# A change to a kernel

A Trainium2 kernel in raw Bass for eight cores. Each change is traced through the code before it is run; then its result is given, and at the end why.

## The inputs

From the reference program:

~~~python
kernel_name = 'mk_sandwich_d1_jaxref_1024_46088b'
def setup_inputs(seed: int = 0):
    np.random.seed(seed)
    _w = jnp.asarray
    def _L0_attn_setup():
        import jax, jax.numpy as jnp
        import numpy as np
        HIDDEN = 1024
        N_HEADS = 16
        HEAD_DIM = HIDDEN // N_HEADS
        WINDOW = 256
        HALF_W = WINDOW // 2
        GLOBAL_TOKENS = (0,)
        def _longformer_mask(seq_len: int) -> jnp.ndarray:
            idx = jnp.arange(seq_len)
            mask = jnp.abs(idx[:, None] - idx[None, :]) <= HALF_W
            for g in GLOBAL_TOKENS:
                if 0 <= g < seq_len:
                    mask = mask.at[g, :].set(True)
                    mask = mask.at[:, g].set(True)
            return mask
        key = jax.random.key(seed)
        ks = jax.random.split(key, 5)
        B, S = (1, 4096)
        scale = 0.02
        return {'x': jax.random.normal(ks[0], (B, S, HIDDEN), dtype=jnp.float32), 'Wq': jax.random.normal(ks[1], (HIDDEN, HIDDEN), dtype=jnp.float32) * scale, 'Wk': jax.random.normal(ks[2], (HIDDEN, HIDDEN), dtype=jnp.float32) * scale, 'Wv': jax.random.normal(ks[3], (HIDDEN, HIDDEN), dtype=jnp.float32) * scale, 'Wo': jax.random.normal(ks[4], (HIDDEN, HIDDEN), dtype=jnp.float32) * scale}
    _L0_attn_in = _L0_attn_setup()
    def _L0_ffn_setup():
        import jax, jax.numpy as jnp
        import numpy as np
        HIDDEN = 1024
        INNER = 4096
        def _weight_quant(w):
            scale = 1.0 / jnp.clip(jnp.mean(jnp.abs(w)), 1e-05)
            wq = jnp.clip(jnp.round(w * scale), -1.0, 1.0) / scale
            return w + jax.lax.stop_gradient(wq - w)
        def _act_quant(x):
            scale = 127.0 / jnp.clip(jnp.max(jnp.abs(x), axis=-1, keepdims=True), 1e-05)
            xq = jnp.clip(jnp.round(x * scale), -128.0, 127.0) / scale
            return x + jax.lax.stop_gradient(xq - x)
        def _bitlinear(x, w):
            return jnp.einsum('bsi,oi->bso', _act_quant(x), _weight_quant(w))
        key = jax.random.key(seed)
        k0, k1, k2, k3 = jax.random.split(key, 4)
        x = jax.random.normal(k0, (4, 2048, HIDDEN), dtype=jnp.float32)
        w_gate = jax.random.normal(k1, (INNER, HIDDEN), dtype=jnp.float32) / np.sqrt(HIDDEN)
        w_up = jax.random.normal(k2, (INNER, HIDDEN), dtype=jnp.float32) / np.sqrt(HIDDEN)
        w_down = jax.random.normal(k3, (HIDDEN, INNER), dtype=jnp.float32) / np.sqrt(INNER)
        return {'x': x, 'w_gate': w_gate, 'w_up': w_up, 'w_down': w_down}
    _L0_ffn_in = _L0_ffn_setup()
    _d = {
        "L0_attn_x": _L0_attn_in["x"],
        "L0_attn_Wq": _L0_attn_in["Wq"],
        "L0_attn_Wk": _L0_attn_in["Wk"],
        "L0_attn_Wv": _L0_attn_in["Wv"],
        "L0_attn_Wo": _L0_attn_in["Wo"],
        "L0_ffn_w_gate": _L0_ffn_in["w_gate"],
        "L0_ffn_w_up": _L0_ffn_in["w_up"],
        "L0_ffn_w_down": _L0_ffn_in["w_down"],
    }
    _x0 = _d["L0_attn_x"]
    _d["L0_attn_x"] = jax.random.normal(jax.random.fold_in(jax.random.key(seed), 1), (32, 2048, 1024), dtype=_x0.dtype)
    del _x0
    return _d
~~~

## The kernel

This version passes the check below. Parts that the changes do not touch are left out, as marked.

~~~python
import numpy as np
from contextlib import ExitStack
import concourse.bass as bass
import concourse.mybir as mybir
from concourse.bass_utils import run_bass_kernel_spmd
F32 = mybir.dt.float32
BF16 = mybir.dt.bfloat16
FP16 = mybir.dt.float16
FP8 = mybir.dt.float8e4
I32 = mybir.dt.int32
AF = mybir.ActivationFunctionType
ALU = mybir.AluOpType
AX = mybir.AxisListType
NCORES = 8
NSEQ = 4
S = 2048
NT = 16
NTILE = NSEQ * NT
H = 1024
HC = 8
NH = 16
INNER = 4096
IC = 32
ICB = 8
EPS = 1e-5
NW = 3
EXPOFF = -12.0
MAGIC = 1536.0
MAGIC23 = 12582912.0
FFN_DIMS = [(H, INNER), (H, INNER), (INNER, H)]
ATT = 5
FIRST = -5
LAST = NTILE + ATT + 1
VP = 132
VW = 8 * VP
def key_tiles(T):
    t = T % NT
    return [(c, T + c - 1) for c in range(3) if 0 <= t + c - 1 < NT]
def is_tile(i):
    return 0 <= i < NTILE
# ... lines 41 to 65 left out
class Plan:
# ... lines 67 to 73 left out
        for key in self.job_at:
# ... lines 75 to 79 left out
    def take(self, *key):
        self.fill[key] = self.n
        self.n += 1
    def unit(self, p, u):
        T = p - ATT
# ... lines 85 to 113 left out
def dma_slot(name, k, slots):
    return name + str((k - 1) % slots), 16 * ((k - 1) // slots + 1)
def k_col(i):
    return 512 * (i // 4 % 3) + 128 * (i % 4)
def q_col(i):
    return 512 * (i // 4 % 2) + 128 * (i % 4)
def bank(h, n):
    return h.work[n % NW]
def tensor_a(t_, h):
    sem, fill = h.sem, h.plan.fill
    seen = set()
    def take(n):
        if n >= NW:
            t_.wait_ge(sem["empty" + str(n % NW)], n // NW)
    def evicted(key):
        if key not in seen:
            seen.add(key)
            n = fill[key]
            t_.wait_ge(sem["empty" + str(n % NW)], n // NW + 1)
    def scores(T, u):
        U = 4 * T + u
# ... lines 135 to 142 left out
        order = [(2 * pr + e, c) for pr in range(2) for c in tiles for e in range(2)]
# ... lines 144 to 152 left out
    def values(T, u):
        U = 4 * T + u
# ... lines 155 to 157 left out
        for _, i in key_tiles(T):
# ... lines 159 to 165 left out
        A = h.A[U % 2]
# ... lines 167 to 180 left out
    def flip(key, src):
        n = fill[key]
        take(n)
        for j in range(4):
            mm = t_.matmul(bank(h, n)[:, 128 * j:128 * (j + 1)],
                           src[:, 128 * j:128 * (j + 1)], h.Ib[:], start=True, stop=True)
        mm.then_inc(sem["fill"], 1)
    def mini_scores(T):
        n = fill["q0s", T]
        t_.wait_ge(sem["q0bd"], T // NT + 1)
        take(n)
        for hc in range(HC):
            kc = 1536 * hc + k_col(T)
            mm = t_.matmul(bank(h, n)[:, 0:16], h.KT[:, kc:kc + 128],
                           h.Q0bd[:, 16 * hc:16 * (hc + 1)],
                           start=(hc == 0), stop=(hc == HC - 1))
        mm.then_inc(sem["fill"], 1)
    def mini_values(T):
        n = fill["q0a", T]
        evicted(("q0s", T))
        take(n)
        for hc in range(HC):
            o = VW * (T % 8) + VP * hc + 2
            t_.matmul(bank(h, n)[:, 2 * hc:2 * hc + 2], h.Vt[:, o:o + 128],
                      h.Aq0[:, 2 * hc:2 * hc + 2], start=True, stop=True)
        t_.matmul(bank(h, n)[:, 16:32], h.onesb[:], h.Aq0[:], start=True,
                  stop=True).then_inc(sem["fill"], 1)
    t_.wait_ge(sem["consts"], 1)
    for p in range(FIRST, LAST + 1):
        T = p - ATT
# ... lines 211 to 305 left out
def vector_a(v, h):
    sem, fill = h.sem, h.plan.fill
    step = 0
    def then(instr):
        nonlocal step
        step += 1
        instr.then_inc(sem["v_step"], 1)
        v.wait_ge(sem["v_step"], step)
    def filled(key):
        n = fill[key]
        v.wait_ge(sem["fill"], n + 1)
        return bank(h, n), sem["empty" + str(n % NW)]
    def stats_x(j):
        q = h.statsA[j % 2]
        ld, val = dma_slot("xld", j + 1, 3)
        v.wait_ge(sem[ld], val)
        v.bn_stats(q[:, 0:6], h.xt[j % 3][:, 0:512])
        then(v.bn_stats(q[:, 6:12], h.xt[j % 3][:, 512:1024]))
        v.bn_aggr(q[:, 12:14], q[:, 0:12]).then_inc(sem["var1"], 1)
    def norm_x(j):
        q = h.statsA[j % 2]
        v.wait_ge(sem["rstd1"], j + 1)
        if j >= 2:
            v.wait_ge(sem["fill"], fill["x", j - 2, 1] + 1)
        v.tensor_scalar(h.xh[j % 2][:], h.xt[j % 3][:], q[:, 12:13], q[:, 15:16],
                        ALU.subtract, ALU.mult).then_inc(sem["xhat"], 1)
    def stats_o(k, key, rows, pj, q):
        for g in range(2):
            n = fill["wo", key, g]
            v.wait_ge(sem["empty" + str(n % NW)], n // NW + 1)
        v.bn_stats(q[0:rows, 0:6], pj[0:rows, 0:512])
        then(v.bn_stats(q[0:rows, 6:12], pj[0:rows, 512:1024]))
        v.bn_aggr(q[0:rows, 12:14], q[0:rows, 0:12]).then_inc(sem["var2"], 1)
    def norm_o(k, rows, pj, q):
        v.wait_ge(sem["rstd2"], k + 1)
        v.tensor_scalar(pj[0:rows, :], pj[0:rows, :], q[0:rows, 12:13], q[0:rows, 15:16],
                        ALU.subtract, ALU.mult).then_inc(sem["y"], 1)
    def mask(T, u):
        U = 4 * T + u
# ... lines 345 to 355 left out
    def norm_av(T, u):
        U = 4 * T + u
        v.wait_ge(sem["valued"], U + 1)
        av = h.AV[:, 0:260].rearrange("p (a b) -> p a b", b=130)
        rc = h.rec[U % 2].rearrange("p (a e) -> p a e", e=2)
        then(v.reciprocal(rc, av[:, :, 0:130:129]))
        v.tensor_tensor(
            h.AO[:, 256 * u:256 * (u + 1)].rearrange("p (a e d) -> p a e d", e=2, d=64),
            av[:, :, 1:129].rearrange("p a (e d) -> p a e d", d=64),
            rc.unsqueeze(3).broadcast_to([128, 2, 2, 64]), ALU.mult,
        ).then_inc(sem["normed"], 1)
    def first_rows(s):
        for e in range(2):
            n = fill["qk", 4 * s, 15]
            v.wait_ge(sem["empty" + str(n % NW)], n // NW + 1)
            if s > 0:
                v.wait_ge(sem["fill"], fill["q0s", NT * s - 1] + 1)
            r = slice(64 * e, 64 * (e + 1))
            q0 = q_col(NT * s)
            cp = v.tensor_copy(h.Q0bd[r, e:e + 127:18], h.QT[r, q0:q0 + 7 * 1024 + 1:1024])
        cp.then_inc(sem["q0bd"], 1)
# ... lines 377 to 394 left out
        ps, empty = filled(("q0a", T))
# ... lines 396 to 410 left out
    for p in range(FIRST, LAST + 1):
        T = p - ATT
        for u in range(4):
# ... lines 414 to 430 left out
            if u >= 2 and is_tile(p + 4):
                j, g = p + 4, u - 2
                ps, empty = filled(("x", j, g))
                v.tensor_copy(
                    h.xhT[j // 4 % 2].rearrange("p (kc i c) -> p kc i c", i=4, c=128)[
                        :, 4 * g:4 * g + 4, j % 4, :],
                    ps.rearrange("p (j c) -> p j c", c=128)).then_inc(empty, 1)
            if u == 2 and is_tile(p + 5):
                norm_x(p + 5)
# ... lines 440 to 451 left out
            if u < 2 and is_tile(p):
                ps, empty = filled(("v", p, u))
                o = VW * (p % 8) + VP * 4 * u
                v.tensor_copy(
                    h.Vt[:, o:o + 4 * VP].rearrange("p (a b) -> p a b", b=VP)[:, :, 2:130],
                    ps.rearrange("p (a b) -> p a b", b=128)).then_inc(empty, 1)
            if u == 3 and p in h.plan.means:
                mi = h.plan.means[p]
# ... lines 460 to 468 left out
def scalar_a(s_, h):
    sem, fill = h.sem, h.plan.fill
    step = 0
    def rstd(q, rows, var, k, done):
        nonlocal step
        s_.wait_ge(sem[var], k + 1)
        step += 1
        s_.activation(q[0:rows, 14:15], q[0:rows, 13:14], AF.Ln,
                      bias=h.c_eps[0:rows, :]).then_inc(sem["s_step"], 1)
        s_.wait_ge(sem["s_step"], step)
        s_.activation(q[0:rows, 15:16], q[0:rows, 14:15], AF.Exp,
                      scale=-0.5).then_inc(sem[done], 1)
    def exps(T, u):
        U = 4 * T + u
        s_.wait_ge(sem["scored"], U + 1)
        a = h.A[U % 2].rearrange("p (e c) -> p e c", e=2)
        ps = h.S.rearrange("p (e c) -> p e c", e=2)[:, :, 0:768]
        if T % NT in (0, NT - 1):
            c = 128 if T % NT == 0 else 0
            a = a.rearrange("p e (h c) -> p e h c", h=2)[:, :, :, c:c + 256]
            ps = ps.rearrange("p e (h c) -> p e h c", h=2)[:, :, :, c:c + 256]
        s_.activation(a, ps, AF.Exp, bias=h.cm12[:]).then_inc(sem["exped"], 1)
    def evict_o(key, k, g, rows, pj):
        n = fill["wo", key, g]
        s_.wait_ge(sem["fill"], n + 1)
        if k >= 2:
            s_.wait_ge(sem["x1"], k - 1)
        s_.activation(pj[0:rows, 512 * g:512 * (g + 1)], bank(h, n)[0:rows, :], AF.Identity,
                      bias=h.czero[0:rows, :]).then_inc(sem["empty" + str(n % NW)], 1)
    s_.wait_ge(sem["consts"], 1)
    for p in range(FIRST, LAST + 1):
        T = p - ATT
        for u in range(4):
            if is_tile(T):
                exps(T, u)
            if u == 0 and is_tile(T) and T % NT >= 2:
                n = fill["s0", T]
                s_.wait_ge(sem["fill"], n + 1)
                s_.activation(h.A0[T % 2][:], bank(h, n)[:, 0:128], AF.Exp,
                              bias=h.cm12[:]).then_inc(sem["empty" + str(n % NW)], 1)
            if u == 2 and is_tile(T):
                n = fill["q0s", T]
                s_.wait_ge(sem["fill"], n + 1)
                s_.activation(h.Aq0[:], bank(h, n)[:, 0:16], AF.Exp,
                              bias=h.cm12[:]).then_inc(sem["empty" + str(n % NW)], 1)
            if u == 0 and is_tile(T - 2):
                rstd(h.statsB[T % 2], 128, "var2", T - 2, "rstd2")
            if u == 1 and is_tile(p + 5):
                rstd(h.statsA[(p + 5) % 2], 128, "var1", p + 5, "rstd1")
            if is_tile(p):
# ... lines 519 to 521 left out
                if c < 8:
                    o = 1536 * c + 512 * (m % 3)
                    s_.activation(h.KT[:, o:o + 512], bank(h, n)[:], AF.Identity,
                                  bias=h.czero[:]).then_inc(sem["empty" + str(n % NW)], 1)
                else:
                    o = 1024 * (c - 8) + 512 * (m % 2)
                    s_.activation(h.QT[:, o:o + 512], bank(h, n)[:], AF.Identity, scale=0.125,
                                  bias=h.czero[:]).then_inc(sem["empty" + str(n % NW)], 1)
            if (p, u) in h.plan.jobs:
                kind, mi, ti = h.plan.jobs[p, u]
# ... lines 532 to 534 left out
                if kind == "abs":
                    s_.wait_ge(sem[ld], val)
                    s_.activation(w[:], w[:], AF.Abs, accum_out=h.sabs[mi][:, ti:ti + 1]
                                  ).then_inc(sem["abs"], 1)
                else:
                    r = h.plan.terns[p, u]
                    s_.wait_ge(sem["rounded"], r + 1)
                    if r >= 2:
                        st, val = dma_slot("wtst", r - 1, 2)
                        s_.wait_ge(sem[st], val)
                    s_.activation(h.wt8[r % 2][:], w[:], AF.Sign, bias=h.cmagic[:],
                                  saturate=False).then_inc(sem["tern"], 1)
# ... lines 547 to 553 left out
def sync_a(q, h):
    sem, plan = h.sem, h.plan
    n_abs = n_tern = 0
    def load_x(j):
        if j >= 3:
            q.wait_ge(sem["xhat"], j - 2)
        ld, _ = dma_slot("xld", j + 1, 3)
        q.dma_start(out=h.xt[j % 3][:],
                    in_=h.xflat[128 * j:128 * (j + 1), :]).then_inc(sem[ld], 16)
    def load_w(k):
        kind, mi, ti = plan.jobs[plan.job_at[k]]
        rows, _ = FFN_DIMS[mi]
        r, cc = ti % (rows // 128), ti // (rows // 128)
        ld, _ = dma_slot("wld", k + 1, 3)
        q.dma_start(out=h.wld[k % 3][:],
                    in_=(h.wg, h.wu, h.wd)[mi][128 * r:128 * (r + 1),
                                               1024 * cc:1024 * (cc + 1)],
                    ).then_inc(sem[ld], 16)
    load_x(0)
    load_x(1)
    for p in range(FIRST, LAST + 1):
        T = p - ATT
# ... lines 576 to 620 left out
def gpsimd_a(g, h):
    sem, plan = h.sem, h.plan
    step = 0
    def done(instr):
        nonlocal step
        step += 1
        instr.then_inc(sem["g_step"], 1)
        g.wait_ge(sem["g_step"], step)
    for w, src, ld in ((h.wkT, h.wk, "wkld"), (h.wvT, h.wv, "wvld"), (h.wqT, h.wq, "wqld"),
                       (h.woT, h.wo, "wold")):
        for hf in range(2):
            g.dma_start(
                out=w.rearrange("p (kc o) -> p kc o", o=H)[:, :, 512 * hf:512 * (hf + 1)],
                in_=src[:, 512 * hf:512 * (hf + 1)].rearrange("(kc p) o -> p kc o", p=128),
            ).then_inc(sem[ld + str(hf)], 16)
    for buf, val in ((h.Ib, 1.0), (h.I16, 1.0)):
        done(g.memset(buf[:], val))
        done(g.affine_select(buf[:], buf[:], [[-1, 128]], ALU.is_equal, 0.0,
                             channel_multiplier=1))
    for buf, val in ((h.onesf32, 1.0), (h.onesb, 1.0), (h.b1536, MAGIC), (h.cm12, EXPOFF),
                     (h.cm1536, -MAGIC), (h.c_eps, EPS), (h.czero, 0.0), (h.cmagic, -MAGIC23),
                     (h.K0bd, 0.0), (h.Q0bd, 0.0), (h.Vt, 1.0), (h.row0, 0.0),
                     (h.mask, 1.0), (h.blocks, 1.0)):
        done(g.memset(buf[:], val))
# ... lines 645 to 656 left out
    for p in range(FIRST, LAST + 1):
        T = p - ATT
        for u in range(4):
            if (p, u) in plan.jobs and plan.jobs[p, u][0] == "tern":
# ... lines 661 to 663 left out
                g.wait_ge(sem["wscale"], mi + 1)
                g.wait_ge(sem[ld], val)
                w = h.wld[k % 3]
                g.tensor_scalar(w[:], w[:], h.wsb[mi][:], MAGIC23, ALU.mult,
                                ALU.add).then_inc(sem["rounded"], 1)
            if u == 1 and is_tile(T - 2):
                k = T - 2
                ld, val = dma_slot("xrld", k + 1, 2)
                g.wait_ge(sem[ld], val)
                g.wait_ge(sem["y"], k + 1)
                if k >= 2:
                    st, val = dma_slot("x1st", k - 1, 2)
                    g.wait_ge(sem[st], val)
                g.tensor_tensor(h.x1s[k % 2][:], h.xr[k % 2][:], h.pj[k % 2][:],
                                ALU.add).then_inc(sem["x1"], 1)
        if T == NTILE + 1:
            g.wait_ge(sem["xr0ld"], 16)
            g.wait_ge(sem["y"], NTILE + 1)
            g.tensor_tensor(h.x10[:], h.xr0[:], h.pj0[:], ALU.add).then_inc(sem["x1"], 1)
NBLK = NTILE * ICB
LAG_T = 9
LAG_D = 10
def flip_order():
    order = [("x", 0, 0), ("x", 0, 1)]
    for b in range(NBLK + LAG_T):
        t, icb = b // ICB, b % ICB
        if icb == 5 and t + 1 < NTILE:
            order += [("x", t + 1, 0), ("x", t + 1, 1)]
        if b >= LAG_T:
            order += [("h", b - LAG_T)]
    return {key: u for u, key in enumerate(order)}
def attention_done(e, h):
    sem, plan = h.sem, h.plan
    e.wait_ge(sem["fill"], plan.n)
    for b in range(NW):
        e.wait_ge(sem["empty" + str(b)], (plan.n - b + NW - 1) // NW)
    e.wait_ge(sem["normed"], 4 * NTILE)
    e.wait_ge(sem["x1"], NTILE + 1)
    for slot in range(2):
        e.wait_ge(sem["x1st" + str(slot)], 16 * (NTILE // 2 + (1 if slot == 0 else 0)))
    for slot in range(2):
        e.wait_ge(sem["wtst" + str(slot)], 16 * 48)
def tensor_b(t_, h):
    sem, ps = h.sem, h.psum
    use = flip_order()
    attention_done(t_, h)
    def flip(key, src):
        u = use[key]
        if u >= 2:
            t_.wait_ge(sem["flip_e"], u - 1)
        for j in range(4):
            mm = t_.matmul(ps["PB"][:, 512 * (u % 2) + 128 * j:512 * (u % 2) + 128 * (j + 1)],
                           src[:, 128 * j:128 * (j + 1)], h.I16[:], start=True, stop=True)
        mm.then_inc(sem["flip_f"], 1)
    def flip_x(t):
        for grp in range(2):
            t_.wait_ge(sem["uact"], 2 * t + grp + 1)
            flip(("x", t, grp), h.uact[t % 2][:, 512 * grp:512 * (grp + 1)])
    flip_x(0)
    for b in range(NBLK + LAG_D):
        t, icb = b // ICB, b % ICB
        if b < NBLK:
            if icb == 0:
                t_.wait_ge(sem["flip_e"], use["x", t, 1] + 1)
            if t == 0:
                t_.wait_ge(sem["wguld" + str(icb)], 32)
            if b >= 2:
                t_.wait_ge(sem["silu"], b - 1)
            for kc in range(HC):
                mm = t_.matmul(h.gate_ps[b % 2], h.xqT[t % 2][:, 128 * kc:128 * (kc + 1)],
                               h.wg_sb[:, INNER * kc + 512 * icb:INNER * kc + 512 * (icb + 1)],
                               start=(kc == 0), stop=(kc == HC - 1))
            mm.then_inc(sem["gate_f"], 1)
            if b >= 2:
                t_.wait_ge(sem["hprod"], b - 1)
            for kc in range(HC):
                mm = t_.matmul(h.up_ps[b % 2], h.xqT[t % 2][:, 128 * kc:128 * (kc + 1)],
                               h.wu_sb[:, INNER * kc + 512 * icb:INNER * kc + 512 * (icb + 1)],
                               start=(kc == 0), stop=(kc == HC - 1))
            mm.then_inc(sem["up_f"], 1)
            if icb == 5 and t + 1 < NTILE:
                flip_x(t + 1)
        if LAG_T <= b < NBLK + LAG_T:
            c = b - LAG_T
            ct, ck = c // ICB, c % ICB
            t_.wait_ge(sem["uh"], 4 * ct + ck // 2 + 1)
            flip(("h", c), h.uh[ct % 2][:, 512 * ck:512 * (ck + 1)])
        if b >= LAG_D:
            c = b - LAG_D
            ct, ck = c // ICB, c % ICB
            t_.wait_ge(sem["flip_e"], use["h", c] + 1)
            if ck == 0 and ct > 0:
                t_.wait_ge(sem["down_e"], ct)
            if ct == 0:
                t_.wait_ge(sem["wdld" + str(ck)], 16)
            for j in range(4):
                ic = 4 * ck + j
                for hf in range(2):
                    mm = t_.matmul(
                        ps["PA"][:, 512 * hf:512 * (hf + 1)],
                        h.hqT[c % 4][:, 128 * j:128 * (j + 1)],
                        h.wd_sb[:, H * ic + 512 * hf:H * ic + 512 * (hf + 1)],
                        start=(ic == 0), stop=(ic == IC - 1))
            if ck == ICB - 1:
                mm.then_inc(sem["down_f"], 1)
def vector_b(v, h):
    sem, ps = h.sem, h.psum
    attention_done(v, h)
    step = h.v_step_a
    def then(instr):
        nonlocal step
        step += 1
        instr.then_inc(sem["v_step"], 1)
        v.wait_ge(sem["v_step"], step)
    def rsqrt(q, a, y):
        v.tensor_scalar(q[:, y + 1:y + 2], q[:, a:a + 1], EPS, -0.5, ALU.add, ALU.mult)
        then(v.tensor_scalar(q[:, y + 2:y + 3], q[:, a:a + 1], EPS, None, ALU.add))
        then(v.tensor_scalar(q[:, y + 3:y + 4].bitcast(I32), q[:, y + 2:y + 3].bitcast(I32),
                             1, None, ALU.logical_shift_right))
        then(v.tensor_scalar(q[:, y:y + 1].bitcast(I32), q[:, y + 3:y + 4].bitcast(I32),
                             -1.0, 1597463007.0, ALU.mult, ALU.add))
        for it in range(3):
            then(v.tensor_scalar(q[:, y + 4:y + 5], q[:, y:y + 1], q[:, y:y + 1],
                                 q[:, y + 1:y + 2], ALU.mult, ALU.mult))
            then(v.tensor_scalar(q[:, y:y + 1], q[:, y + 4:y + 5], 1.5, q[:, y:y + 1],
                                 ALU.add, ALU.mult))
    def stats(t):
        q = h.statsC[t % 4]
        ld, val = dma_slot("x1ld", t + 1, 6)
        v.wait_ge(sem[ld], val)
        xs = h.x1t[t % 6]
        v.bn_stats(q[:, 32:38], xs[:, 0:512])
        v.bn_stats(q[:, 38:44], xs[:, 512:1024])
        v.reduce_max(q[:, 2:3], xs[:], AX.X)
        then(v.tensor_reduce(q[:, 3:4], xs[:], AX.X, ALU.min))
        then(v.bn_aggr(q[:, 0:2], q[:, 32:44]))
        v.tensor_tensor(q[:, 4:5], q[:, 2:3], q[:, 0:1], ALU.subtract)
        then(v.tensor_tensor(q[:, 5:6], q[:, 0:1], q[:, 3:4], ALU.subtract))
        then(v.tensor_tensor(q[:, 5:6], q[:, 4:5], q[:, 5:6], ALU.max))
    def quant(t):
# ... lines 804 to 813 left out
        then(v.tensor_scalar(q[:, 14:15], q[:, 14:15], MAGIC, None, ALU.add))
        for hf in range(2):
            c = slice(512 * hf, 512 * (hf + 1))
            v.tensor_scalar(h.uact[t % 2][:, c], h.x1t[t % 6][:, c], q[:, 13:14],
                            q[:, 14:15], ALU.mult, ALU.add).then_inc(sem["uact"], 1)
    def scales_h(t):
        q = h.statsC[t % 4]
        v.wait_ge(sem["hmax"], ICB * (t + 1))
        then(v.tensor_reduce(q[:, 21:22], h.hpart[t % 2][:], AX.X, ALU.max))
        then(v.tensor_scalar(q[:, 21:22], q[:, 21:22], 1e-5, None, ALU.max))
        then(v.reciprocal(q[:, 22:23], q[:, 21:22]))
        v.tensor_scalar(q[:, 20:21], q[:, 21:22], 1.0 / 127.0, h.dqb[2][:], ALU.mult,
                        ALU.mult)
        v.tensor_scalar(q[:, 19:20], q[:, 22:23], 127.0, None,
                        ALU.mult).then_inc(sem["hscale"], 1)
    def out_norm(t):
        q = h.statsC[t % 4]
        d = h.d_sb[t % 2]
        v.wait_ge(sem["down_e"], t + 1)
        v.bn_stats(q[:, 44:50], d[:, 0:512])
        then(v.bn_stats(q[:, 50:56], d[:, 512:1024]))
        then(v.bn_aggr(q[:, 24:26], q[:, 44:56]))
        rsqrt(q, 25, 26)
        if t >= 2:
            so, val = dma_slot("outst", t - 1, 2)
            v.wait_ge(sem[so], val)
        then(v.tensor_scalar(d[:], d[:], q[:, 24:25], q[:, 26:27], ALU.subtract, ALU.mult))
        v.tensor_tensor(h.out_sb[t % 2][:], h.x1t[t % 6][:], d[:],
                        ALU.add).then_inc(sem["out"], 1)
    stats(0)
    quant(0)
    for t in range(NTILE):
        q = h.statsC[t % 4]
        for icb in range(ICB):
            b = ICB * t + icb
            c = slice(512 * icb, 512 * (icb + 1))
            v.wait_ge(sem["silu"], b + 1)
            v.wait_ge(sem["up_f"], b + 1)
            if t >= 2 and icb == 0:
                v.wait_ge(sem["uh"], 4 * (t - 1))
            v.scalar_tensor_tensor(h.Hb[t % 2][:, c], h.gs_sb[b % 2][:], q[:, 18:19],
                                   h.up_ps[b % 2], ALU.mult,
                                   ALU.mult).then_inc(sem["hprod"], 1)
            v.wait_ge(sem["hprod"], b + 1)
            v.tensor_reduce(h.hpart[t % 2][:, icb:icb + 1], h.Hb[t % 2][:, c], AX.X,
                            ALU.max, apply_absolute_value=True).then_inc(sem["hmax"], 1)
            if icb == 1 and t + 1 < NTILE:
                stats(t + 1)
            if icb == 2 and t + 1 < NTILE:
                quant(t + 1)
            if icb == 4 and t >= 2:
                out_norm(t - 2)
        scales_h(t)
    out_norm(NTILE - 2)
    out_norm(NTILE - 1)
def scalar_b(s_, h):
    sem, ps = h.sem, h.psum
    use = flip_order()
    attention_done(s_, h)
    def evict_x(t):
        for grp in range(2):
            u = use["x", t, grp]
            s_.wait_ge(sem["flip_f"], u + 1)
            s_.activation(h.xqT[t % 2][:, 512 * grp:512 * (grp + 1)],
                          ps["PB"][:, 512 * (u % 2):512 * (u % 2) + 512], AF.Identity,
                          bias=h.cm1536[:]).then_inc(sem["flip_e"], 1)
    def round_h(t, part):
        if part == 0:
            s_.wait_ge(sem["hscale"], t + 1)
        c = slice(1024 * part, 1024 * (part + 1))
        s_.activation(h.uh[t % 2][:, c], h.Hb[t % 2][:, c], AF.Identity,
                      scale=h.statsC[t % 4][:, 19:20],
                      bias=h.b1536[:]).then_inc(sem["uh"], 1)
    evict_x(0)
    for b in range(NBLK + LAG_D + 1):
        t, icb = b // ICB, b % ICB
        if b > LAG_D and (b - LAG_D) % ICB == 0:
            dt = (b - LAG_D) // ICB - 1
            s_.wait_ge(sem["down_f"], dt + 1)
            if dt >= 2:
                s_.wait_ge(sem["out"], dt - 1)
            s_.activation(h.d_sb[dt % 2][:], ps["PA"][:], AF.Identity,
                          scale=h.statsC[dt % 4][:, 20:21],
                          bias=h.czero[:]).then_inc(sem["down_e"], 1)
        if b < NBLK:
            s_.wait_ge(sem["gate_f"], b + 1)
            if icb == 0:
                s_.wait_ge(sem["uact"], 2 * (t + 1))
            if b >= 2:
                s_.wait_ge(sem["hprod"], b - 1)
            s_.activation(h.gs_sb[b % 2][:], h.gate_ps[b % 2], AF.Silu,
                          scale=h.statsC[t % 4][:, 17:18],
                          bias=h.czero[:]).then_inc(sem["silu"], 1)
        if icb < 2 and 0 < t <= NTILE:
            round_h(t - 1, 2 * icb)
            round_h(t - 1, 2 * icb + 1)
        if icb == 5 and t + 1 < NTILE:
            evict_x(t + 1)
        if LAG_T <= b < NBLK + LAG_T:
            c = b - LAG_T
            u = use["h", c]
            s_.wait_ge(sem["flip_f"], u + 1)
            s_.activation(h.hqT[c % 4][:], ps["PB"][:, 512 * (u % 2):512 * (u % 2) + 512],
                          AF.Identity, bias=h.cm1536[:]).then_inc(sem["flip_e"], 1)
def sync_b(q, h):
    sem = h.sem
    attention_done(q, h)
    def load_x1(t):
        if t >= 6:
            q.wait_ge(sem["out"], t - 5)
        ld, _ = dma_slot("x1ld", t + 1, 6)
        q.dma_start(out=h.x1t[t % 6][:],
                    in_=h.x1d[128 * t:128 * (t + 1), :]).then_inc(sem[ld], 16)
    load_x1(0)
    for icb in range(ICB):
        for dst, src in ((h.wg_sb, h.wgTd), (h.wu_sb, h.wuTd)):
            q.dma_start(
                out=dst.rearrange("p (kc i) -> p kc i", i=INNER)[
                    :, :, 512 * icb:512 * (icb + 1)],
                in_=src[:, 512 * icb:512 * (icb + 1)].rearrange("(kc p) n -> p kc n", p=128),
            ).then_inc(sem["wguld" + str(icb)], 16)
        if icb == 0:
            load_x1(1)
    for ck in range(ICB):
        q.dma_start(
            out=h.wd_sb[:, 4 * H * ck:4 * H * (ck + 1)].rearrange("p (ic o) -> p ic o", o=H),
            in_=h.wdTd[512 * ck:512 * (ck + 1), :].rearrange("(ic p) o -> p ic o", p=128),
        ).then_inc(sem["wdld" + str(ck)], 16)
    for t in range(2, 5):
        load_x1(t)
    for to in range(NTILE):
        if to + 5 < NTILE:
            load_x1(to + 5)
        q.wait_ge(sem["out"], to + 1)
        so, _ = dma_slot("outst", to + 1, 2)
        q.dma_start(out=h.yflat[128 * to:128 * (to + 1), :],
                    in_=h.out_sb[to % 2][:]).then_inc(sem[so], 16)
    for slot in range(2):
        q.wait_ge(sem["outst" + str(slot)], 16 * NTILE // 2)
SEMS = (["consts", "g_step", "v_step", "s_step", "scored", "exped", "masked",
         "valued", "normed", "fill", "k0bd", "q0bd", "ao0", "var1", "rstd1", "xhat",
         "var2", "rstd2", "y", "x1", "xr0ld", "abs", "sabs", "wscale", "rounded", "tern",
         "flip_f", "flip_e", "gate_f", "silu", "up_f", "hprod", "hmax", "hscale", "uh",
         "uact", "down_f", "down_e", "out"]
        + [n + str(i) for n, k in (("empty", NW), ("wkld", 2), ("wvld", 2), ("wqld", 2),
                                   ("wold", 2), ("wld", 3), ("xld", 3), ("xrld", 2),
                                   ("x1st", 2), ("wtst", 2), ("x1ld", 6), ("wguld", 8),
                                   ("wdld", 8), ("outst", 2))
           for i in range(k)])
def build():
    nc = bass.Bass("TRN2", target_bir_lowering=False)
    h = Kern()
    h.plan = Plan()
    h.x = nc.dram_tensor("x", [NSEQ, S, H], F32, kind="ExternalInput").ap()
    h.xflat = h.x.rearrange("s t h -> (s t) h")
    h.wq = nc.dram_tensor("wq", [H, H], F32, kind="ExternalInput").ap()
    h.wk = nc.dram_tensor("wk", [H, H], F32, kind="ExternalInput").ap()
    h.wv = nc.dram_tensor("wv", [H, H], F32, kind="ExternalInput").ap()
    h.wo = nc.dram_tensor("wo", [H, H], F32, kind="ExternalInput").ap()
    h.wg = nc.dram_tensor("wg", [H, INNER], F32, kind="ExternalInput").ap()
    h.wu = nc.dram_tensor("wu", [H, INNER], F32, kind="ExternalInput").ap()
    h.wd = nc.dram_tensor("wd", [INNER, H], F32, kind="ExternalInput").ap()
    h.y = nc.dram_tensor("y", [NSEQ, S, H], F32, kind="ExternalOutput").ap()
    h.yflat = h.y.rearrange("s t h -> (s t) h")
    h.x1d = nc.dram_tensor("x1d", [NSEQ * S, H], BF16, kind="Internal").ap()
    h.wgTd = nc.dram_tensor("wgTd", [H, INNER], FP8, kind="Internal").ap()
    h.wuTd = nc.dram_tensor("wuTd", [H, INNER], FP8, kind="Internal").ap()
    h.wdTd = nc.dram_tensor("wdTd", [INNER, H], FP8, kind="Internal").ap()
    with ExitStack() as es:
        def sb(name, shape, dt):
            return es.enter_context(nc.sbuf_tensor(name, shape, dt))
        h.Ib = sb("Ib", [128, 128], BF16)
        h.I16 = sb("I16", [128, 128], FP16)
        h.onesf32 = sb("onesf32", [128, 128], F32)
        h.onesb = sb("onesb", [128, 128], BF16)
        h.b1536 = sb("b1536", [128, 1], F32)
        h.cm12 = sb("cm12", [128, 1], F32)
        h.cm1536 = sb("cm1536", [128, 1], F32)
        h.cmagic = sb("cmagic", [128, 1], F32)
        h.c_eps = sb("c_eps", [128, 1], F32)
        h.czero = sb("czero", [128, 1], F32)
        h.wsb = [sb(f"wsb{i}", [128, 1], F32) for i in range(3)]
        h.dqb = [sb(f"dqb{i}", [128, 1], F32) for i in range(3)]
        h.sem = {n: es.enter_context(nc.semaphore(n)) for n in SEMS}
        with ExitStack() as ea:
            def sa(name, shape, dt):
                return ea.enter_context(nc.sbuf_tensor(name, shape, dt))
            h.S = ea.enter_context(nc.psum_tensor("S", [128, 2048], F32))
            h.AV = ea.enter_context(nc.psum_tensor("AV", [128, 512], F32))
            h.work = [ea.enter_context(nc.psum_tensor(f"W{i}", [128, 512], F32))
# ... lines 1004 to 1041 left out
                def _(t):
                    tensor_a(t, h)
                @block.vector
                def _(v):
                    vector_a(v, h)
                @block.scalar
                def _(s_):
                    scalar_a(s_, h)
                @block.sync
                def _(q):
                    sync_a(q, h)
                @block.gpsimd
                def _(g):
                    gpsimd_a(g, h)
        with ExitStack() as eb:
            def sc(name, shape, dt):
                return eb.enter_context(nc.sbuf_tensor(name, shape, dt))
            h.psum = {}
            for p, w in (("PA", 1024), ("PB", 1024), ("PC", 512), ("PD", 512), ("PE", 512),
                         ("PF", 512)):
                h.psum[p] = eb.enter_context(nc.psum_tensor(p, [128, w], F32))
# ... lines 1063 to 1067 left out
            h.Hb = [sc(f"Hb{i}", [128, INNER], BF16) for i in range(2)]
            h.xqT = [sc(f"xqT{i}", [128, 1024], BF16) for i in range(2)]
            h.x1t = [sc(f"x1t{i}", [128, 1024], BF16) for i in range(6)]
            h.uact = [sc(f"uact{i}", [128, 1024], FP16) for i in range(2)]
            h.uh = [sc(f"uh{i}", [128, INNER], FP16) for i in range(2)]
            h.hqT = [sc(f"hqT{i}", [128, 512], BF16) for i in range(4)]
            h.gs_sb = [sc(f"gs_sb{i}", [128, 512], BF16) for i in range(2)]
            h.d_sb = [sc(f"d_sb{i}", [128, 1024], BF16) for i in range(2)]
            h.out_sb = [sc(f"out_sb{i}", [128, 1024], F32) for i in range(2)]
# ... lines 1077 to 1080 left out
                def _(t):
                    tensor_b(t, h)
                @block.vector
                def _(v):
                    vector_b(v, h)
                @block.scalar
                def _(s_):
                    scalar_b(s_, h)
                @block.sync
                def _(q):
                    sync_b(q, h)
    return nc
_PROGRAM_CACHE = {}
def _get_program():
    if "nc" not in _PROGRAM_CACHE:
        _PROGRAM_CACHE["nc"] = build()
    return _PROGRAM_CACHE["nc"]
# ... lines 1098 to 1118 left out
~~~

## The check

Each version is built for the chip and then run in the instruction-level simulator with its race detector on. The run must end, and the outputs must be finite and agree with the reference within bounds. A version can fail by a data race, a semaphore race, a deadlock, NaN or inf, wrong values, a read of memory that it has not written, or a refusal by the build. The simulator fills memory that was never written with NaN and refuses most reads of bytes that still belong to an earlier tile.

## Change 1, to the kernel above

~~~diff
--- before.py
+++ after.py
@@ -633,12 +633,12 @@
                 out=w.rearrange("p (kc o) -> p kc o", o=H)[:, :, 512 * hf:512 * (hf + 1)],
                 in_=src[:, 512 * hf:512 * (hf + 1)].rearrange("(kc p) o -> p kc o", p=128),
             ).then_inc(sem[ld + str(hf)], 16)
-    for buf, val in ((h.Ib, 1.0), (h.I16, 1.0)):
+    for buf, val in ((h.Ib, 1.0),):
         done(g.memset(buf[:], val))
         done(g.affine_select(buf[:], buf[:], [[-1, 128]], ALU.is_equal, 0.0,
                              channel_multiplier=1))
     for buf, val in ((h.onesf32, 1.0), (h.onesb, 1.0), (h.b1536, MAGIC), (h.cm12, EXPOFF),
-                     (h.cm1536, -MAGIC), (h.c_eps, EPS), (h.czero, 0.0), (h.cmagic, -MAGIC23),
+                     (h.c_eps, EPS), (h.czero, 0.0), (h.cmagic, -MAGIC23),
                      (h.K0bd, 0.0), (h.Q0bd, 0.0), (h.Vt, 1.0), (h.row0, 0.0),
                      (h.mask, 1.0), (h.blocks, 1.0)):
         done(g.memset(buf[:], val))
@@ -681,17 +681,7 @@
             g.wait_ge(sem["y"], NTILE + 1)
             g.tensor_tensor(h.x10[:], h.xr0[:], h.pj0[:], ALU.add).then_inc(sem["x1"], 1)
 NBLK = NTILE * ICB
-LAG_T = 9
 LAG_D = 10
-def flip_order():
-    order = [("x", 0, 0), ("x", 0, 1)]
-    for b in range(NBLK + LAG_T):
-        t, icb = b // ICB, b % ICB
-        if icb == 5 and t + 1 < NTILE:
-            order += [("x", t + 1, 0), ("x", t + 1, 1)]
-        if b >= LAG_T:
-            order += [("h", b - LAG_T)]
-    return {key: u for u, key in enumerate(order)}
 def attention_done(e, h):
     sem, plan = h.sem, h.plan
     e.wait_ge(sem["fill"], plan.n)
@@ -705,26 +695,13 @@
         e.wait_ge(sem["wtst" + str(slot)], 16 * 48)
 def tensor_b(t_, h):
     sem, ps = h.sem, h.psum
-    use = flip_order()
     attention_done(t_, h)
-    def flip(key, src):
-        u = use[key]
-        if u >= 2:
-            t_.wait_ge(sem["flip_e"], u - 1)
-        for j in range(4):
-            mm = t_.matmul(ps["PB"][:, 512 * (u % 2) + 128 * j:512 * (u % 2) + 128 * (j + 1)],
-                           src[:, 128 * j:128 * (j + 1)], h.I16[:], start=True, stop=True)
-        mm.then_inc(sem["flip_f"], 1)
-    def flip_x(t):
-        for grp in range(2):
-            t_.wait_ge(sem["uact"], 2 * t + grp + 1)
-            flip(("x", t, grp), h.uact[t % 2][:, 512 * grp:512 * (grp + 1)])
-    flip_x(0)
     for b in range(NBLK + LAG_D):
         t, icb = b // ICB, b % ICB
         if b < NBLK:
             if icb == 0:
-                t_.wait_ge(sem["flip_e"], use["x", t, 1] + 1)
+                fl, val = dma_slot("xqT", t + 1, 2)
+                t_.wait_ge(sem[fl], val)
             if t == 0:
                 t_.wait_ge(sem["wguld" + str(icb)], 32)
             if b >= 2:
@@ -741,17 +718,12 @@
                                h.wu_sb[:, INNER * kc + 512 * icb:INNER * kc + 512 * (icb + 1)],
                                start=(kc == 0), stop=(kc == HC - 1))
             mm.then_inc(sem["up_f"], 1)
-            if icb == 5 and t + 1 < NTILE:
-                flip_x(t + 1)
-        if LAG_T <= b < NBLK + LAG_T:
-            c = b - LAG_T
-            ct, ck = c // ICB, c % ICB
-            t_.wait_ge(sem["uh"], 4 * ct + ck // 2 + 1)
-            flip(("h", c), h.uh[ct % 2][:, 512 * ck:512 * (ck + 1)])
         if b >= LAG_D:
             c = b - LAG_D
             ct, ck = c // ICB, c % ICB
-            t_.wait_ge(sem["flip_e"], use["h", c] + 1)
+            if ck % 2 == 0:
+                fl, val = dma_slot("hqT", 4 * ct + ck // 2 + 1, 4)
+                t_.wait_ge(sem[fl], val)
             if ck == 0 and ct > 0:
                 t_.wait_ge(sem["down_e"], ct)
             if ct == 0:
@@ -761,7 +733,7 @@
                 for hf in range(2):
                     mm = t_.matmul(
                         ps["PA"][:, 512 * hf:512 * (hf + 1)],
-                        h.hqT[c % 4][:, 128 * j:128 * (j + 1)],
+                        h.hqT[ct % 2][:, 128 * ic:128 * (ic + 1)],
                         h.wd_sb[:, H * ic + 512 * hf:H * ic + 512 * (hf + 1)],
                         start=(ic == 0), stop=(ic == IC - 1))
             if ck == ICB - 1:
@@ -814,8 +786,21 @@
         then(v.tensor_scalar(q[:, 14:15], q[:, 14:15], MAGIC, None, ALU.add))
         for hf in range(2):
             c = slice(512 * hf, 512 * (hf + 1))
-            v.tensor_scalar(h.uact[t % 2][:, c], h.x1t[t % 6][:, c], q[:, 13:14],
-                            q[:, 14:15], ALU.mult, ALU.add).then_inc(sem["uact"], 1)
+            then(v.tensor_scalar(h.uact[:, c], h.x1t[t % 6][:, c], q[:, 13:14], q[:, 14:15],
+                                 ALU.mult, ALU.add))
+        if t >= 2:
+            fl, val = dma_slot("xqT", t - 1, 2)
+            v.wait_ge(sem[fl], val)
+        v.tensor_scalar(h.xq[t % 2][:], h.uact[:], -MAGIC, None,
+                        ALU.add).then_inc(sem["xq"], 1)
+    def whole_h(t, part):
+        c = slice(1024 * part, 1024 * (part + 1))
+        v.wait_ge(sem["uh"], 4 * t + part + 1)
+        if t >= 2:
+            fl, val = dma_slot("hqT", 4 * (t - 2) + part + 1, 4)
+            v.wait_ge(sem[fl], val)
+        v.tensor_scalar(h.hq[t % 2][:, c], h.uh[part % 2][:], -MAGIC, None,
+                        ALU.add).then_inc(sem["hq"], 1)
     def scales_h(t):
         q = h.statsC[t % 4]
         v.wait_ge(sem["hmax"], ICB * (t + 1))
@@ -857,6 +842,9 @@
             v.wait_ge(sem["hprod"], b + 1)
             v.tensor_reduce(h.hpart[t % 2][:, icb:icb + 1], h.Hb[t % 2][:, c], AX.X,
                             ALU.max, apply_absolute_value=True).then_inc(sem["hmax"], 1)
+            if icb < 2 and t > 0:
+                whole_h(t - 1, 2 * icb)
+                whole_h(t - 1, 2 * icb + 1)
             if icb == 1 and t + 1 < NTILE:
                 stats(t + 1)
             if icb == 2 and t + 1 < NTILE:
@@ -864,27 +852,22 @@
             if icb == 4 and t >= 2:
                 out_norm(t - 2)
         scales_h(t)
+    for part in range(4):
+        whole_h(NTILE - 1, part)
     out_norm(NTILE - 2)
     out_norm(NTILE - 1)
 def scalar_b(s_, h):
     sem, ps = h.sem, h.psum
-    use = flip_order()
     attention_done(s_, h)
-    def evict_x(t):
-        for grp in range(2):
-            u = use["x", t, grp]
-            s_.wait_ge(sem["flip_f"], u + 1)
-            s_.activation(h.xqT[t % 2][:, 512 * grp:512 * (grp + 1)],
-                          ps["PB"][:, 512 * (u % 2):512 * (u % 2) + 512], AF.Identity,
-                          bias=h.cm1536[:]).then_inc(sem["flip_e"], 1)
     def round_h(t, part):
         if part == 0:
             s_.wait_ge(sem["hscale"], t + 1)
         c = slice(1024 * part, 1024 * (part + 1))
-        s_.activation(h.uh[t % 2][:, c], h.Hb[t % 2][:, c], AF.Identity,
+        if 4 * t + part >= 2:
+            s_.wait_ge(sem["hq"], 4 * t + part - 1)
+        s_.activation(h.uh[part % 2][:], h.Hb[t % 2][:, c], AF.Identity,
                       scale=h.statsC[t % 4][:, 19:20],
                       bias=h.b1536[:]).then_inc(sem["uh"], 1)
-    evict_x(0)
     for b in range(NBLK + LAG_D + 1):
         t, icb = b // ICB, b % ICB
         if b > LAG_D and (b - LAG_D) % ICB == 0:
@@ -898,7 +881,7 @@
         if b < NBLK:
             s_.wait_ge(sem["gate_f"], b + 1)
             if icb == 0:
-                s_.wait_ge(sem["uact"], 2 * (t + 1))
+                s_.wait_ge(sem["xq"], t + 1)
             if b >= 2:
                 s_.wait_ge(sem["hprod"], b - 1)
             s_.activation(h.gs_sb[b % 2][:], h.gate_ps[b % 2], AF.Silu,
@@ -907,14 +890,6 @@
         if icb < 2 and 0 < t <= NTILE:
             round_h(t - 1, 2 * icb)
             round_h(t - 1, 2 * icb + 1)
-        if icb == 5 and t + 1 < NTILE:
-            evict_x(t + 1)
-        if LAG_T <= b < NBLK + LAG_T:
-            c = b - LAG_T
-            u = use["h", c]
-            s_.wait_ge(sem["flip_f"], u + 1)
-            s_.activation(h.hqT[c % 4][:], ps["PB"][:, 512 * (u % 2):512 * (u % 2) + 512],
-                          AF.Identity, bias=h.cm1536[:]).then_inc(sem["flip_e"], 1)
 def sync_b(q, h):
     sem = h.sem
     attention_done(q, h)
@@ -924,6 +899,21 @@
         ld, _ = dma_slot("x1ld", t + 1, 6)
         q.dma_start(out=h.x1t[t % 6][:],
                     in_=h.x1d[128 * t:128 * (t + 1), :]).then_inc(sem[ld], 16)
+    def flip_x(t):
+        q.wait_ge(sem["xq"], t + 1)
+        if t >= 2:
+            q.wait_ge(sem["up_f"], ICB * (t - 1))
+        fl, _ = dma_slot("xqT", t + 1, 2)
+        q.dma_start(out=h.xqT[t % 2].rearrange("p (kc t) -> p kc t", t=128),
+                    in_=h.xq[t % 2][:], transpose=True).then_inc(sem[fl], 16)
+    def flip_h(t, part):
+        q.wait_ge(sem["hq"], 4 * t + part + 1)
+        if t >= 2:
+            q.wait_ge(sem["down_f"], t - 1)
+        fl, _ = dma_slot("hqT", 4 * t + part + 1, 4)
+        c = slice(1024 * part, 1024 * (part + 1))
+        q.dma_start(out=h.hqT[t % 2][:, c].rearrange("p (kc t) -> p kc t", t=128),
+                    in_=h.hq[t % 2][:, c], transpose=True).then_inc(sem[fl], 16)
     load_x1(0)
     for icb in range(ICB):
         for dst, src in ((h.wg_sb, h.wgTd), (h.wu_sb, h.wuTd)):
@@ -934,6 +924,7 @@
             ).then_inc(sem["wguld" + str(icb)], 16)
         if icb == 0:
             load_x1(1)
+            flip_x(0)
     for ck in range(ICB):
         q.dma_start(
             out=h.wd_sb[:, 4 * H * ck:4 * H * (ck + 1)].rearrange("p (ic o) -> p ic o", o=H),
@@ -941,24 +932,32 @@
         ).then_inc(sem["wdld" + str(ck)], 16)
     for t in range(2, 5):
         load_x1(t)
-    for to in range(NTILE):
-        if to + 5 < NTILE:
-            load_x1(to + 5)
-        q.wait_ge(sem["out"], to + 1)
-        so, _ = dma_slot("outst", to + 1, 2)
-        q.dma_start(out=h.yflat[128 * to:128 * (to + 1), :],
-                    in_=h.out_sb[to % 2][:]).then_inc(sem[so], 16)
+    for t in range(NTILE + 2):
+        if 0 < t <= NTILE:
+            for part in range(4):
+                flip_h(t - 1, part)
+        if t + 1 < NTILE:
+            flip_x(t + 1)
+        if t >= 2:
+            to = t - 2
+            q.wait_ge(sem["out"], to + 1)
+            so, _ = dma_slot("outst", to + 1, 2)
+            q.dma_start(out=h.yflat[128 * to:128 * (to + 1), :],
+                        in_=h.out_sb[to % 2][:]).then_inc(sem[so], 16)
+            if to + 5 < NTILE:
+                load_x1(to + 5)
     for slot in range(2):
         q.wait_ge(sem["outst" + str(slot)], 16 * NTILE // 2)
 SEMS = (["consts", "g_step", "v_step", "s_step", "scored", "exped", "masked",
          "valued", "normed", "fill", "k0bd", "q0bd", "ao0", "var1", "rstd1", "xhat",
          "var2", "rstd2", "y", "x1", "xr0ld", "abs", "sabs", "wscale", "rounded", "tern",
-         "flip_f", "flip_e", "gate_f", "silu", "up_f", "hprod", "hmax", "hscale", "uh",
-         "uact", "down_f", "down_e", "out"]
+         "gate_f", "silu", "up_f", "hprod", "hmax", "hscale", "uh",
+         "xq", "hq", "down_f", "down_e", "out"]
         + [n + str(i) for n, k in (("empty", NW), ("wkld", 2), ("wvld", 2), ("wqld", 2),
                                    ("wold", 2), ("wld", 3), ("xld", 3), ("xrld", 2),
                                    ("x1st", 2), ("wtst", 2), ("x1ld", 6), ("wguld", 8),
-                                   ("wdld", 8), ("outst", 2))
+                                   ("wdld", 8), ("outst", 2),
+                                   ("xqT", 2), ("hqT", 4))
            for i in range(k)])
 def build():
     nc = bass.Bass("TRN2", target_bir_lowering=False)
@@ -983,12 +982,10 @@
         def sb(name, shape, dt):
             return es.enter_context(nc.sbuf_tensor(name, shape, dt))
         h.Ib = sb("Ib", [128, 128], BF16)
-        h.I16 = sb("I16", [128, 128], FP16)
         h.onesf32 = sb("onesf32", [128, 128], F32)
         h.onesb = sb("onesb", [128, 128], BF16)
         h.b1536 = sb("b1536", [128, 1], F32)
         h.cm12 = sb("cm12", [128, 1], F32)
-        h.cm1536 = sb("cm1536", [128, 1], F32)
         h.cmagic = sb("cmagic", [128, 1], F32)
         h.c_eps = sb("c_eps", [128, 1], F32)
         h.czero = sb("czero", [128, 1], F32)
@@ -1068,9 +1065,11 @@
             h.Hb = [sc(f"Hb{i}", [128, INNER], BF16) for i in range(2)]
             h.xqT = [sc(f"xqT{i}", [128, 1024], BF16) for i in range(2)]
             h.x1t = [sc(f"x1t{i}", [128, 1024], BF16) for i in range(6)]
-            h.uact = [sc(f"uact{i}", [128, 1024], FP16) for i in range(2)]
-            h.uh = [sc(f"uh{i}", [128, INNER], FP16) for i in range(2)]
-            h.hqT = [sc(f"hqT{i}", [128, 512], BF16) for i in range(4)]
+            h.uact = sc("uact", [128, 1024], FP16)
+            h.xq = [sc(f"xq{i}", [128, 1024], BF16) for i in range(2)]
+            h.uh = [sc(f"uh{i}", [128, 1024], FP16) for i in range(2)]
+            h.hq = [sc(f"hq{i}", [128, INNER], BF16) for i in range(2)]
+            h.hqT = [sc(f"hqT{i}", [128, INNER], BF16) for i in range(2)]
             h.gs_sb = [sc(f"gs_sb{i}", [128, 512], BF16) for i in range(2)]
             h.d_sb = [sc(f"d_sb{i}", [128, 1024], BF16) for i in range(2)]
             h.out_sb = [sc(f"out_sb{i}", [128, 1024], F32) for i in range(2)]
~~~

### Trace

1. The hunks, in order.
- `gpsimd_a`: the fills of `h.I16` and `h.cm1536` go.
- `flip_order`, `LAG_T`, and the PE flips through `ps["PB"]` go, with waits on `uact`, `uh`, `flip_e`.
- `tensor_b` waits on DMA semaphores `xqT0..1` and `hqT0..3`; stationary becomes `h.hqT[ct % 2][:, 128*ic:...]`.
- `vector_b`: single `uact`, new `xq`, new `whole_h` (`uh` to `hq`), four calls after the loop.
- `scalar_b`: evictions go; `round_h` uses `uh[part % 2]` and waits on `hq`.
- `sync_b`: `flip_x` and `flip_h` as transposing DMAs; a new loop order of loads and stores.
- `SEMS` and SBUF declarations follow.

2. Removed names. The printed uses of `I16`, `cm1536`, `flip_f`, `flip_e` and `uact` as a semaphore all disappear. Hidden uses cannot be judged. The `PB` banks lose their printed writers and readers together.

3. Space. Old: 4096 + 16384 + 4096 = 24576 bytes per partition. New: `uact` 2048, `xq` 4096, `uh` 4096, `hq` 16384, `hqT` 16384, making 43008. Growth is 18432. HWDGE cannot cast, so the three FFN weights loaded from FP8 are 32 KiB each, 96 KiB in all. The other printed phase buffers add about 46 KiB, giving roughly 185 KiB with the new ones. This is below the 208 KiB the Trainium skill gives in its SBUF page, with over 20 KiB left for small hidden tiles.

4. Operands. `transpose=True` is issued on SP with bf16 source and SBUF destination, 128 partitions. Input `[128, 1024]` gives output `[128, 8, 128]`, so `out[p, kc, t]` is column `128*kc + p` of row `t`. Part c covers ic 8c to 8c+7, which is ck 2c and 2c+1, matching `ck // 2`. All printed transposes of this phase are on one stream.

5. Values. 1536 plus an integer of at most 127 in magnitude is exact in fp16; subtracting `MAGIC` leaves integers that bf16 holds. Same numbers as before.

6. `uact`, `xq`, `xqT`. Both `uact` halves end in `then`, so the `xq` instruction reads landed data. quant(2) rewrites `xq[0]` after `xqT0 >= 16`, the end of flip_x(0). flip_x(2) waits `up_f >= 8`, so tile 0 has read `xqT[0]`, and the tensor wait on `xqT0 >= 16` is past. The two flips of one semaphore are never both open. Scalar's scale column is covered by `xq >= t+1`, which follows the old `uact` point.

7. `uh` and `hq`. round_h number n = 4t+part waits `hq >= n-1`, so number n-2, the previous reader of that slot, is finished. For n = 2 this is `hq >= 1`. whole_h(t, part) waits for value 16*(t-1) on `hqT{part}`, which is flip_h(t-2, part). flip_h(t) waits `down_f >= t-1`, so tile t-2 has been read from `hqT[t % 2]`. `Hb` keeps its wait `uh >= 4*(t-1)`. The buffers are safe.

8. Does anything cycle? First trip: flip_x(0) waits on quant(0), which needs only load 0. Loop t=0 waits `xq >= 2`, from vector b=10/8-free block icb 2.
   Correction: quant(1) runs at b=2. At t=1, flip_h(0, *) follows vector b=8 and 9; flip_x(2) follows b=10; tensor first needs `hqT0` at b=10, behind gate/up of b=10, which vector needs for quant(2). No cycle. At t=2 the store wait `out >= 1` needs down of tile 0, complete at tensor b=17; scalar takes it at b=18, vector at b=20. Middle t=30 repeats this by 8s. Last: flip_h(63, *) at sync t=64 comes after the wait `out >= 62`; round_h(63) runs at scalar b=512 and 513, whole_h(63) precedes out_norm(62). It ends.

9. Does one `hqT` semaphore serve two open transfers? Slot is the part, not the tile parity: flip_h(t, 3) and flip_h(t+1, 3) both add 16 to `hqT3`. No line in `flip_h` waits for flip_h(t, 3). The order must come from elsewhere. whole_h(t+1, 3) runs at vector b=8t+17 after `up_f >= 8t+18`. Tensor issues that up block after its b=8t+16 down step, c=8t+6, ck=6, which waits `hqT3 >= 16*(t+1)`. For t=0: b=17, c=6, value 16. So the earlier flip is complete before the later one is issued. Parts 0 to 2 are waited at ck 0, 2, 4, earlier still. In the steady state it closes.

10. Does that chain hold for the last tile? whole_h(63, 3) is called after the vector loop, not at a block 513. The last `up_f` wait of vector is 512, from tensor b=511, which follows down steps up to b=510, c=500, ck=4. So tile 62 has been waited on `hqT0`, `hqT1`, `hqT2` only. Tensor's wait `hqT3 >= 1008` for tile 62 is at c=502, b=512, after `up_f` reached 512.

11. Could another wait supply it? round_h(63, 3) needs `hscale >= 64` and `hq >= 254`; scalar b=512 and 513 have no gate wait, and scalar's last `down_f` wait is 62 at b=506. whole_h(63, 3) itself waits `hqT3 >= 992`, tile 61. Sync waits `hq >= 256`, `down_f >= 62`, `out >= 62`. None implies the end of flip_h(62, 3) or the tensor wait at b=512. So flip_h(63, 3) can be issued with flip_h(62, 3) formally open, and the wait for 1008 can be filled by increments of either. Being both on SP does not order them: the Trainium skill's DMA page says completion is not FIFO per issuing engine, and that two DMAs in flight on one semaphore can let a wait pass before the first has landed.

12. Weighing. Memory reuse, values and progress close. The one open place is `hqT3` between tiles 62 and 63, where the block that ordered the steady state is missing. In time flip_h(62, 3) has several blocks to land, so wrong data is unlikely, but an order-based detector should report the semaphore. The forecast is a semaphore race at the tail, with some chance that the detector accepts same-queue increments.

Verdict before the run: it fails with a semaphore race (chance of passing: 35 in 100).

### Result

The version failed with a semaphore race.

~~~text
SemaphoreRace: SP (I-50531) increments semaphore 190:hqT3 from 1008 to 1024 and is not ordered after PE (I-37754)'s wait for it >= 1008, which can be met by SP (I-50517) (incremented it to 1008) and also by this update: on hardware the wait may pass after either.
~~~

## Trying a fix

Steps 9 to 11 found it: the SP update of `hqT3` from 1008 to 1024 is `flip_h(63, 3)`, and the PE wait for 1008 is tile 62's. Before its transfer, `flip_h` has to wait for the same part's previous count, which the tail does not imply.

~~~diff
--- before.py
+++ after.py
@@ -911,5 +911,7 @@
         if t >= 2:
             q.wait_ge(sem["down_f"], t - 1)
-        fl, _ = dma_slot("hqT", 4 * t + part + 1, 4)
+        fl, val = dma_slot("hqT", 4 * t + part + 1, 4)
+        if t > 0:
+            q.wait_ge(sem[fl], val - 16)
         c = slice(1024 * part, 1024 * (part + 1))
         q.dma_start(out=h.hqT[t % 2][:, c].rearrange("p (kc t) -> p kc t", t=128),
~~~

For `flip_h(63, 3)` the new wait is `hqT3 >= 1008`, so the update to 1024 is ordered after the increments that PE's wait counted. The same holds for every part, and for the waits in `whole_h`. Each new wait depends only on a transfer issued one tile earlier, so it adds no cycle. `xqT` is already closed by `up_f`. No buffer or count changes; a fault hidden behind the first message or in left-out lines is the remaining risk. Chance of passing: 90 in 100.

The patched version passed the check.

The run confirms that no race report remains and that the version ends with matching values; the patched version was not run on a chip. The patch cures the fault. The printed waits already give its order in the steady state and for parts 0 to 2 of tile 63, so what it gives up is the possible overlap of the last two part-3 transfers. The printed `xqT` lines need no such wait.

## Why change 1 failed

The deciding rule is in the Trainium skill's DMA page: two DMAs in flight on one semaphore can fill a wait before the earlier one has landed. Before the change no DMA semaphore counted `hqT`; scalar's `flip_e` increments did, one after another on one engine. On a chip PE could read stale `hqT[0]`; the code permits this, and it was not run there.

The trace in hindsight. The forecast was right. Steps 9 to 11 decided it and hold: the slot is the part, the `up_f` chain stops short at the tail, and no other wait replaces it.

Step 12's doubt was whether the detector accepts same-queue increments. The message settles it for this pair: it does not. An increment that the wait did not count is safe when it is ordered after the wait, or after the increments that the wait counted. The patched version supplies the second order, and passed.

Steps 2 and 3 leave hidden uses and the left-out weight declarations open; the FP8 weights' 96 KiB is inferred. "several blocks to land" in step 12 is an estimate.

To carry over. When successive DMAs share a completion semaphore, check that each increment follows every wait on the previous value or the increments which that wait counted, and repeat the check for calls moved past the loop, where a per-iteration wait that gave the order no longer runs.
